# A change to a kernel

A Trainium2 kernel in Tile for eight cores. Each change is traced through the code before it is run; then its result is given, and at the end why.

## The inputs

From the reference program:

~~~python
kernel_name = 'mk_adaln_d1_jaxref_r8_78a280'
~~~

The reference program's inputs, by name, type and shape, before any split over the cores:

~~~text
L0_attn_x: bfloat16 [16, 256, 128]
L0_attn_time_decay: bfloat16 [1, 1, 128]
L0_attn_time_first: bfloat16 [1, 1, 128]
L0_attn_time_mix_k: bfloat16 [1, 1, 128]
L0_attn_time_mix_v: bfloat16 [1, 1, 128]
L0_attn_time_mix_r: bfloat16 [1, 1, 128]
L0_attn_Wk: bfloat16 [128, 128]
L0_attn_Wv: bfloat16 [128, 128]
L0_attn_Wr: bfloat16 [128, 128]
L0_attn_Wo: bfloat16 [128, 128]
L0_ffn_gate_w: bfloat16 [8, 128]
L0_ffn_w1: bfloat16 [8, 512, 128]
L0_ffn_w2: bfloat16 [8, 128, 512]
L0_ffn_w3: bfloat16 [8, 512, 128]
L0_c: bfloat16 [16, 128]
L0_wmod: bfloat16 [128, 768]
~~~

## The kernel

This version passes the check below.

~~~python
from contextlib import ExitStack
import concourse.bass as bass
from concourse.masks import make_identity
from concourse import mybir
F32 = mybir.dt.float32
BF16 = mybir.dt.bfloat16
F16 = mybir.dt.float16
U32 = mybir.dt.uint32
I32 = mybir.dt.int32
ALU = mybir.AluOpType
ACTF = mybir.ActivationFunctionType
AX = mybir.AxisListType
ET = mybir.EngineType
R8 = [list(range(8))]
EIGHT = ("core_a", "core_b", "hbm")
ORDER = """
dum st0 csx vf0 csa rsa0 csr rsb0 csm c2h xh0 c2l W1024 xt0 wt0 modm1 st1 modm2 wa0 vf1 wt1 wt2 wb0 gt0 vf2
wa1 mc0 moda gt1 modc rsa1 vf3 wb1 h0 g1 g2 vf4 mc4 gc0 rsb1 num wa2 W640 k0 xh1 wdx gs0 gc1 wdm wb2 g3 gs1
xt1 g4 sp0 wos gt2 v0 h1 dd0 gc2 ea10 k1 fa20 vcp0 fa10 gs2 ee10 ea20 fe20 r0 fe10 sp1 f2v0 ee20 sb0 nv0 v1
erA0 dd1 d1a0 sa0 erB0 r1 ea11 fa11 d1b0 vcp1 nu0 fe11 fa21 wot na0 ee11 d20 gwt fe21 rcA0 sb1 f2v1 erA1 rcB0
d1a1 ea21 yT0 sa1 woc ee21 nu1 W2944 wo0 erB1 d1b1 gwc x20 nv1 d21 s20 rcA1 rcB1 na1 r2a0 yT1 r2b0 tab xh20
W3328 wo1 x21 W512 xt20 s21 h20 h2f0 r2a1 W1152 A0 r2b1 A1 S0 gate0 xh21 S1 B0 A2 R0L M0 B1 S2 xt21 A3 R0ma
R0mb C1 R0Ln R0ia B2 R0D R0Z1 B3 h2f1 h21 A4 R0E S3 R0ib gate1 R0Z2 M2 R0X S4 A5 R1L R0T1 R0OH R1mb S5 R0T2
W384 A6 R1ib R1ma R0T3 R1Ln S6 A7 R1D R0E1 R1Z1 R1E R0E2 S7 R1Z2 W384 A8 R1ia R0sm M1 R1X S8 A9 R0rs R1T1 R1OH
R0OS R1T2 S9 W384 A10 R0wt M3 wb_mm1 S10 wtp0 R1T3 A11 wb_c1 R1E1 wr0 A12 R1E2 S11 wtd0 R1sm wb_mm0 X02 R1rs
S12 R1OS A13 X03 R1wt B4 wb_c0 wtp1 B5 M4 S13 B6 A14 C5 P0 A15 P1 B7 S14 D0 wr1 P2 S15 D1 wtd1 A16 P3 D2 M6
S16 D3 D4 M5 A17 A18 M7 S17 D5 D6 X04 S18 D7 A19 X05 A20 S19 B8 B9 X06 S20 M8 B10 A21 C9 X07 A22 M10 B11 S21
B12 M9 B13 C11 X100 M12 D8 X101 C13 D9 B14 M11 X102 S22 B15 M13 X103 D10 C14 M15 X104 B16 D11 X105 B17 M14
X106 D12 M16 X107 B18 D13 X110 M17 C18 D14 X111 B19 X112 D15 M18 B20 X113 M19 yb0 B21 X114 A23 C20 X115 ft0
D16 C21 X116 fo0 B22 D17 M20 X117 S23 A24 M21 bc0 B23 C22 D18 M23 S24 A25 B24 S25 D19 M22 A26 C24 B25 D20 S26
M24 A27 B26 C25 D21 A28 S27 M25 B27 out0 C26 D22 M27 A29 S28 B28 D23 M26 S29 D24 A30 C28 A31 B29 S30 M28 D25
S31 M29 B30 D26 yb10 B31 M30 D27 ft10 D28 M31 D29 D30 fo10 D31 bc10 yb11 ft11 fo11 bc11 out10 out11
"""
def input_shard_spec():
    return {
        "L0_attn_x": (EIGHT, None, None),
        "L0_c": (EIGHT, None),
        "L0_ffn_w1": (EIGHT, None, None),
        "L0_ffn_w2": (EIGHT, None, None),
        "L0_ffn_w3": (EIGHT, None, None),
    }
def kernel(tc, ins, outs):
    nc = tc.nc
    V, S, G, T, SP = nc.vector, nc.scalar, nc.gpsimd, nc.tensor, nc.sync
    x_in = ins["L0_attn_x"]
    out = outs[0]
    with (
        ExitStack() as wctx,
        tc.sbuf_pool(name="const", bufs=1) as cp,
        tc.sbuf_pool(name="wts", bufs=1) as wp,
        tc.sbuf_pool(name="att", bufs=2) as ap,
        tc.sbuf_pool(name="moe", bufs=14) as mp,
        tc.psum_pool(name="ps", bufs=2) as pp,
        tc.tile_pool(name="dram", bufs=1, space=bass.MemoryType.DRAM) as dp,
        tc.manual_schedule(engines={ET.PE, ET.Activation, ET.DVE, ET.Pool, ET.SP}),
    ):
        NB = {"A": 2, "K": 2, "R": 3, "Y": 1}
        def bank(tag, dt=F32, n=512):
            return pp.tile([128, n], dt, name="ps" + tag, tag=tag, bufs=NB[tag])
        S.preload_act_table_set("natural_log_exp_and_others")
        x = cp.tile([128, 2, 2, 128], BF16, name="x")
        wl = [wp.tile([128, 512], BF16, name=f"wl{m}") for m in range(3)]
        wq = [wp.tile([128, 128], BF16, name=f"wq{m}") for m in range(4)]
        wmod = wp.tile([128, 768], BF16, name="wmod")
        cT = cp.tile([128, 2], BF16, name="cT")
        vec = [cp.tile([128, 1], BF16, name=f"vec{i}") for i in range(5)]
        gw = wp.tile([8, 128], BF16, name="gw")
        VN = ("time_mix_k", "time_mix_v", "time_mix_r", "time_decay", "time_first")
        def ld_x(q, b):
            q.dma_start(out=x[:, b], in_=x_in[b].rearrange("(p j) c -> p j c", j=2))
        def ld_vec(q, i):
            q.dma_start(out=vec[i][:], in_=ins["L0_attn_" + VN[i]].rearrange("a b c -> c (a b)"))
        def ld_up(q, m, n):
            q.dma_start(out=wl[m][:].rearrange("p (j h) -> p j h", j=4), in_=ins[n][0].rearrange("(p j) h -> p j h", j=4))
        def ld_w(q, i):
            q.dma_start(out=wq[i][:], in_=ins["L0_attn_" + ("Wk", "Wv", "Wr", "Wo")[i]][:, :])
        warm = cp.tile([128, 512], BF16, name="warm")
        V.memset(warm[:], 0.0)
        identf = cp.tile([128, 128], F32, name="identf")
        make_identity(nc, identf[:])
        ident = cp.tile([128, 128], BF16, name="ident")
        V.tensor_copy(ident[:], identf[:])
        epst = cp.tile([128, 1], F32, name="epst")
        V.memset(epst[:], 1e-5)
        wall = [wp.tile([128, 8, 512], BF16, name=f"wall{m}") for m in range(3)]
        cw = wctx.enter_context(tc.collective(replica_groups=R8, shared_outs=[wa[:] for wa in wall], sems=3, stream="w"))
        ld_x(SP, 0)
        S.dma_start(out=cT[:], in_=ins["L0_c"].rearrange("b c -> c b"))
        ld_w(G, 1)
        ld_vec(SP, 0)
        S.dma_start(out=wmod[:], in_=ins["L0_wmod"][:, :])
        ld_w(G, 2)
        ld_up(SP, 0, "L0_ffn_w1")
        ld_w(S, 0)
        ld_x(SP, 1)
        ld_up(G, 1, "L0_ffn_w3")
        ld_vec(SP, 1)
        ld_vec(SP, 2)
        ld_vec(SP, 3)
        ld_vec(SP, 4)
        ld_w(SP, 3)
        SP.dma_start(out=gw[:], in_=ins["L0_ffn_gate_w"][:, :])
        SP.dma_start(out=wl[2][:], in_=ins["L0_ffn_w2"][0])
        nhalf = cp.tile([128, 1], F32, name="nhalf")
        V.memset(nhalf[:], -0.5)
        c38 = cp.tile([128, 1], F32, name="c38")
        V.memset(c38[:], 38.0)
        iotai = cp.tile([128, 8], U32, name="iotai")
        G.iota(iotai[:], pattern=[[1, 8]], base=0, channel_multiplier=0)
        st_ = [{n: ap.tile([128, 257], F32, name=n) for n in ("h", "pr", "sa", "sb")} for _ in range(2)]
        for s in st_:
            for n, v in (("h", 0.0), ("pr", -1e38), ("sa", 0.0), ("sb", 0.0)):
                V.memset(s[n][:, 0:1], v)
        wps = bank("Y")
        def dummy(n, cols=512):
            for _ in range(n):
                T.matmul(wps[:, 0:cols], lhsT=warm[:, 0:128], rhs=warm[:, 0:cols], start=True, stop=True)
        mod = cp.tile([128, 6, 2], F32, name="mod")
        vecf = cp.tile([128, 5], F32, name="vecf")
        wdec = cp.tile([128, 1], F32, name="wdec")
        nu = cp.tile([128, 1], F32, name="nu")
        wA = [wp.tile([128, 128], F32, name=f"wA{i}") for i in range(3)]
        wB = [wp.tile([128, 128], F32, name=f"wB{i}") for i in range(3)]
        def w_a(i):
            wqp = OPS["wqp"]
            S.activation(wA[i][:], wqp[:, i * 128 : (i + 1) * 128], ACTF.Copy, scale=vecf[:, i : i + 1])
        def w_b(i, act):
            wqp = OPS["wqp"]
            if act:
                S.activation(wB[i][:], wqp[:, i * 128 : (i + 1) * 128], ACTF.Copy, scale=om[:, i : i + 1])
                return
            V.tensor_sub(wB[i][:], wqp[:, i * 128 : (i + 1) * 128], wA[i][:])
        def to_f32(i):
            G.tensor_copy(vecf[:, i : i + 1], vec[i][:])
        def ln_stats(b, src):
            s = st_[b]
            st = ap.tile([128, 2, 6], F32, name="st")
            mv = ap.tile([128, 2, 2], F32, name="mv")
            for j in range(2):
                V.bn_stats(st[:, j], src[:, j])
            for j in range(2):
                V.bn_aggr(mv[:, j], st[:, j])
            s["mv"] = mv
        def ln_rs_a(b, pool_pow=False):
            s = st_[b]
            s["rs"] = rs = ap.tile([128, 2], F32, name="rs")
            if pool_pow:
                G.tensor_scalar_add(rs[:], s["mv"][:, :, 1], 1e-5)
            else:
                S.activation(rs[:], s["mv"][:, :, 1], ACTF.Ln, bias=epst[:])
        def ln_rs_b(b, pool_pow=False):
            rs = st_[b]["rs"]
            if pool_pow:
                G.tensor_tensor(rs[:], rs[:], nhalf[:].to_broadcast([128, 2]), ALU.pow)
            else:
                S.activation(rs[:], rs[:], ACTF.Exp, scale=-0.5)
        def ln_nm(b):
            s = st_[b]
            nm = ap.tile([128, 2], F32, name="nm")
            V.scalar_tensor_tensor(nm[:], s["mv"][:, :, 0], -1.0, s["rs"][:], ALU.mult, ALU.mult)
            s["nm"] = nm
        def ln_xh(b, src, act):
            s = st_[b]
            dst = ap.tile([128, 2, 128], F32, name="xh")
            for j in range(2):
                if act:
                    S.activation(dst[:, j], src[:, j], ACTF.Identity, bias=s["nm"][:, j : j + 1], scale=s["rs"][:, j : j + 1])
                else:
                    V.tensor_scalar(dst[:, j], src[:, j], s["mv"][:, j, 0:1], s["rs"][:, j : j + 1], ALU.subtract, ALU.mult)
            s["xh"] = dst
        def xh_t(b):
            s = st_[b]
            s["tp"] = bank("A")
            for j in range(2):
                T.transpose(s["tp"][:, j * 128 : (j + 1) * 128], s["xh"][:, j], identf[:])
        woT = wp.tile([128, 2, 128], F16, name="woT")
        gg = cp.tile([128, 2, 2], F32, name="gg")
        gwT = wp.tile([128, 8], F32, name="gwT")
        wog = cp.tile([128, 2, 128], F32, name="wog")
        def wo_scale():
            for b in range(2):
                S.activation(wog[:, b], wq[3][:], ACTF.Copy, scale=gg[:, 0, b : b + 1])
        wst, wpt = {}, {}
        def gather_t(m):
            pt = bank("R", BF16, 512)
            for j in range(4):
                src = wl[m][:, j * 128 : (j + 1) * 128] if m < 2 else wl[2][:].rearrange("p (q j) -> p j q", j=4)[:, j]
                T.transpose(pt[:, j * 128 : (j + 1) * 128], src, ident[:])
            wpt[m] = pt
        def gather_c(m, act):
            wst[m] = wp.tile([128, 512], BF16, name=f"wst{m}")
            if act:
                S.copy(wst[m][:], wpt[m][:])
            else:
                V.tensor_copy(wst[m][:], wpt[m][:])
        def gather_s(m):
            inc = cw.remote_dma_broadcast_einops(wall[m][:], wst[m][:], remote_sem=cw.sems[m], repeat="R p f -> S p R f")
            cw.wait_inc(cw.sems[m], inc, acquire=[wall[m][:]])
        x2 = cp.tile([128, 2, 2, 128], F32, name="x2")
        def h_(b):
            s = st_[b]
            S.activation(s["h"][:, 1:257].rearrange("c (p j) -> c j p", j=2), s["tp"][:, 0:256].rearrange("c (j p) -> c j p", j=2),
                         ACTF.Identity, bias=mod[:, 0, b : b + 1], scale=mod[:, 1, b : b + 1])
        def proj(b, i):
            s = st_[b]
            if i == 0:
                s["k"] = bank("K")[:, 0:256]
            elif i == 1:
                s["vr"] = bank("R")
            dst = s["k"] if i == 0 else s["vr"][:, (i - 1) * 256 : i * 256]
            T.matmul(dst, lhsT=wA[i][:], rhs=s["h"][:, 1:257], start=True, stop=False)
            T.matmul(dst, lhsT=wB[i][:], rhs=s["h"][:, 0:256], start=False, stop=True)
        def att(n, dt=F32):
            return ap.tile([128, 256], dt, name=n)
        def scan_p(b):
            s = st_[b]
            V.tensor_tensor_scan(s["pr"][:, 1:257], wdec[:].to_broadcast([128, 256]), s["k"], -1e38, ALU.add, ALU.max)
        def dd(b):
            s = st_[b]
            s["d"] = att("d")
            V.tensor_sub(s["d"][:], s["k"], s["pr"][:, 0:256])
        def v_copy(b):
            s = st_[b]
            s["v"] = att("v")
            S.copy(s["v"][:], s["vr"][:, 0:256])
        def scan_b(b):
            s = st_[b]
            V.tensor_tensor_scan(s["sb"][:, 1:257], s["f1"][:], s["f2"][:], 0.0, ALU.mult, ALU.add)
        def f2v_(b, eng):
            s = st_[b]
            s["f2v"] = att("f2v")
            eng.tensor_mul(s["f2v"][:], s["f2"][:], s["v"][:] if "v" in s else s["vr"][:, 0:256])
        def scan_a(b):
            s = st_[b]
            V.tensor_tensor_scan(s["sa"][:, 1:257], s["f1"][:], s["f2v"][:], 0.0, ALU.mult, ALU.add)
        def den2(b):
            s = st_[b]
            V.scalar_tensor_tensor(s["den"][:], s["er"][:], 1.0, s["den"][:], ALU.add, ALU.mult)
        def nv_(b, eng):
            s = st_[b]
            s["nv"] = att("nv")
            eng.tensor_mul(s["nv"][:], s["e2"][:], s["v"][:] if "v" in s else s["vr"][:, 0:256])
        def num_(b, eng):
            s = st_[b]
            s["num"] = att("num")
            eng.tensor_mul(s["num"][:], s["e1"][:], s["sa"][:, 0:256])
        def num_add(b, eng):
            s = st_[b]
            eng.tensor_add(s["num"][:], s["num"][:], s["nv"][:])
        def yT_(b, eng):
            s = st_[b]
            s["yT"] = att("yT", F16)
            eng.tensor_mul(s["yT"][:], s["num"][:], s["den"][:])
        def wo_mm(b):
            s = st_[b]
            s["po"] = bank("A")
            for j in range(2):
                T.matmul(s["po"][:, j * 128 : (j + 1) * 128], lhsT=s["yT"][:].rearrange("d (p j) -> d j p", j=2)[:, j], rhs=woT[:, b], start=True, stop=True)
        def x2_(b):
            V.tensor_add(x2[:, b], st_[b]["po"][:, 0:256].rearrange("p (j c) -> p j c", j=2), x[:, b])
        def gate(b):
            s = st_[b]
            lp = bank("A")
            for j in range(2):
                T.matmul(lp[:, j * 8 : (j + 1) * 8], lhsT=s["h2f"][:, j * 128 : (j + 1) * 128], rhs=gwT[:], start=True, stop=True)
            s["lp"] = lp
        def route_ops(b, exp):
            s = st_[b]
            sh = [128, 2, 2, 8]
            L, Ln, m8 = (ap.tile([128, 2, 8], F32, name=n) for n in ("L", "Ln", "m8"))
            i8 = ap.tile([128, 2, 8], U32, name="i8")
            D, Z, OH, E = (ap.tile(sh, F32, name=n) for n in ("D", "Z", "OH", "E"))
            sm = ap.tile([128, 2, 2], F32, name="sm")
            wt = ap.tile([128, 2, 8], BF16, name="wt")
            s["wt"] = wt
            Lb = L[:].unsqueeze(2).to_broadcast(sh)
            Mb = m8[:, :, 0:2].unsqueeze(3).to_broadcast(sh)
            return {
                "L": lambda: V.tensor_copy(L[:], s["lp"][:, 0:16].rearrange("p (j e) -> p j e", j=2)),
                "ma": lambda: V.max(m8[:, 0], L[:, 0]),
                "mb": lambda: V.max(m8[:, 1], L[:, 1]),
                "D": lambda: V.tensor_sub(D[:], Lb, Mb),
                "E": lambda: V.tensor_scalar(E[:], D[:], 0.0, 1.0 if exp else 0.5, ALU.min, ALU.mult),
                "X": lambda: S.activation(E[:], E[:], ACTF.Exp if exp else ACTF.Tanh),
                "ia": lambda: V.max_index(i8[:, 0], m8[:, 0], L[:, 0]),
                "ib": lambda: V.max_index(i8[:, 1], m8[:, 1], L[:, 1]),
                "Ln": lambda: V.tensor_scalar_mul(Ln[:], L[:], -1.0),
                "Z1": lambda: V.tensor_tensor(Z[:], Ln[:].unsqueeze(2).to_broadcast(sh), Mb, ALU.max),
                "OH": lambda: V.tensor_tensor(OH[:], iotai[:].unsqueeze(1).unsqueeze(1).to_broadcast(sh),
                                              i8[:, :, 0:2].unsqueeze(3).to_broadcast(sh), ALU.is_equal),
                "Z2": lambda: V.scalar_tensor_tensor(Z[:], D[:], 50.0, Z[:], ALU.mult, ALU.add),
                "T1": lambda: V.tensor_scalar(D[:], E[:], -1.0, 1.0, ALU.mult, ALU.add),
                "T2": lambda: V.reciprocal(D[:], D[:]),
                "T3": lambda: V.scalar_tensor_tensor(E[:], E[:], 1.0, D[:], ALU.add, ALU.mult),
                "E1": lambda: V.scalar_tensor_tensor(E[:], Z[:], 0.0, E[:], ALU.is_ge, ALU.mult),
                "E2": lambda: V.scalar_tensor_tensor(E[:, :, 1], OH[:, :, 0], 0.0, E[:, :, 1], ALU.is_equal, ALU.mult),
                "sm": lambda: V.reduce_sum(sm[:], E[:], axis=AX.X),
                "rs": lambda: V.reciprocal(sm[:], sm[:]),
                "OS": lambda: V.tensor_tensor(OH[:], OH[:], sm[:].unsqueeze(3).to_broadcast(sh), ALU.mult),
                "wt": lambda: V.tensor_add(wt[:], OH[:, :, 0], OH[:, :, 1]),
            }
        o = cp.tile([128, 2, 2, 128], BF16, name="o")
        og = [wp.tile([128, 8, 256], BF16, name="og0")]
        oh = [wp.tile([64, 8, 256], BF16, name=f"oh{h}") for h in range(2)]
        wtB = [cp.tile([128, 8, 256], BF16, name=f"wtB{b}") for b in range(2)]
        NPE = 2
        ACT_WB, ACT_GC = (), (1, 2)
        NPOST = 2
        wbs = {}
        def route_mm(i):
            wbs[i] = wb = bank("A")
            for e in range(2):
                for j in range(2):
                    T.matmul(wb[:, e * 256 + j * 128 : e * 256 + (j + 1) * 128],
                             lhsT=st_[0]["wt"][:, j, 2 * i + e : 2 * i + e + 1].to_broadcast([128, 128]), rhs=ident[:], start=True, stop=True)
        def route_c(i):
            S.copy(wtB[0][:, 2 * i : 2 * i + 2], wbs[i][:].rearrange("p (e t) -> p e t", e=2))
        wrs = [ap.tile([8, 256], BF16, name="wr") for _ in range(2)]
        def dram_t(b):
            wbs["t", b] = bank("A", BF16, 512)
            for j in range(2):
                T.transpose(wbs["t", b][0:8, j * 128 : (j + 1) * 128], st_[b]["wt"][:, j], ident[:])
        def dram_c(b):
            V.tensor_copy(wrs[b][:], wbs["t", b][0:8, 0:256])
        def dram_d(b):
            e0 = 2 * NPE if b == 0 else 0
            wd = dp.tile([8, 256], BF16, name=f"wd{b}")
            SP.dma_start(out=wd[e0:8], in_=wrs[b][e0:8])
            SP.dma_start(out=wtB[b][:, e0:8], in_=wd[e0:8].unsqueeze(0).to_broadcast([128, 8 - e0, 256]))
        yacc = {}
        xes = {}
        hsq = {}
        pbs = {}
        sls = {}
        pas = {}
        def tok(t, h):
            return t[:].rearrange("c (j p) -> c j p", j=2)[:, :, h * 64 : (h + 1) * 64]
        def up(tag, w, rhs, e, q, half):
            ps = bank(tag)
            for k in range(4 if half else 2):
                fc = k if half else 2 * q + k
                n = 128 if half else 256
                dst = ps[:, k * n : (k + 1) * n]
                if half:
                    dst = dst.rearrange("f (j p) -> f j p", j=2)
                T.matmul(dst, lhsT=wall[w][:, e, fc * 128 : (fc + 1) * 128], rhs=rhs, start=True, stop=True)
            return ps
        def up_a1(b, e, q):
            h2 = st_[b]["h2"]
            pas[b, e, q] = up("K", 0, tok(h2, q) if b else h2[:], e, q, b)
        def up_a2(b, e, q):
            sl = mp.tile([128, 512], BF16, name="sl")
            S.activation(sl[:], pas[b, e, q][:], ACTF.Silu)
            sls[b, e, q] = sl
        def xe_(b, e):
            xe = mp.tile([128, 256], BF16, name="xe")
            G.tensor_mul(xe[:], wtB[b][:, e], st_[b]["h2"][:])
            xes[b, e] = xe
        def xe_half(e, h):
            xe = mp.tile([128, 2, 64], BF16, name="xeh")
            G.tensor_mul(xe[:], wtB[1][:, e].rearrange("c (j p) -> c j p", j=2)[:, :, h * 64 : (h + 1) * 64], tok(st_[1]["h2"], h))
            xes[1, e, h] = xe
        def up_b(b, e, q):
            if b:
                rhs = xes[1, e, q][:]
            else:
                rhs = (st_[0]["h2"] if e < NPOST else xes[0, e])[:]
            pbs[b, e, q] = up("R", 1, rhs, e, q, b)
        def mult(b, e, q):
            pb, sl = pbs[b, e, q], sls[b, e, q]
            hh = mp.tile([128, 512], BF16, name="hh")
            V.tensor_mul(hh[:], pb[:], sl[:])
            hsq[b, e, q] = hh
        def b_copy(b, e, q):
            bs = mp.tile([128, 512], BF16, name="bs")
            S.copy(bs[:], pbs[b, e, q][:])
            pbs[b, e, q] = bs
        def post_scale(b, e, q):
            hh = hsq[b, e, q]
            h3 = mp.tile([128, 512], BF16, name="h3")
            V.tensor_mul(h3[:].rearrange("p (k t) -> p k t", k=2), hh[:].rearrange("p (k t) -> p k t", k=2),
                         wtB[b][:, e].unsqueeze(1).to_broadcast([128, 2, 256]))
            hsq[b, e, q] = h3
        def down(b, e, q):
            if (e, q) == (0, 0):
                yacc[b] = bank("Y")[:, 0:256]
            for k in range(4 if b else 2):
                fc = k if b else 2 * q + k
                n = 128 if b else 256
                T.matmul(yacc[b][:, q * 128 : (q + 1) * 128] if b else yacc[b], lhsT=wall[2][:, e, fc * 128 : (fc + 1) * 128],
                         rhs=hsq[b, e, q][:, k * n : (k + 1) * n], start=e == 0 and fc == 0, stop=e == 7 and fc == 3)
        def half_y(h):
            yb = mp.tile([128, 128], BF16, name="ybh")
            S.activation(yb[:], yacc[1][:, h * 128 : (h + 1) * 128], ACTF.Copy, scale=gg[:, 1, 1:2])
            OPS["ybh", h] = yb
        def half_t(h):
            OPS["fph", h] = fp = bank("A", BF16, 512)
            for j in range(2):
                T.transpose(fp[h * 64 : (h + 1) * 64, j * 128 : (j + 1) * 128], OPS["ybh", h][:, j * 64 : (j + 1) * 64], ident[:])
        def half_o(h):
            r = slice(h * 64, (h + 1) * 64)
            V.tensor_add(o[r, 1], OPS["fph", h][r, 0:256].rearrange("p (j c) -> p j c", j=2), x2[r, 1])
        def half_s(h):
            co = OPS["co"]
            inc = co.remote_dma_broadcast_einops(oh[h][:], o[h * 64 : (h + 1) * 64, 1].rearrange("p j c -> p (j c)"), remote_sem=co.sems[h], repeat="R p f -> S p R f")
            co.wait_inc(co.sems[h], inc, acquire=[oh[h][:]])
        def half_out(h):
            SP.dma_start(out=out.rearrange("(r b) (p j) c -> b p r (j c)", b=2, j=2)[1][h * 64 : (h + 1) * 64], in_=oh[h][:])
        def finish1(b):
            yb = mp.tile([128, 256], BF16, name="yb")
            S.activation(yb[:], yacc[b], ACTF.Copy, scale=gg[:, 1, b : b + 1])
            st_[b]["yb"] = yb
        def finish_t(b):
            yb = st_[b]["yb"]
            st_[b]["fp"] = fp = bank("A", BF16, 512)
            for j in range(2):
                T.transpose(fp[:, j * 128 : (j + 1) * 128], yb[:, j * 128 : (j + 1) * 128], ident[:])
        def finish_o(b):
            V.tensor_add(o[:, b], st_[b]["fp"][:, 0:256].rearrange("p (j c) -> p j c", j=2), x2[:, b])
        def finish_s(b):
            with tc.collective(replica_groups=R8, shared_outs=[og[b][:]], sems=1, stream=f"o{b}") as cc:
                inc = cc.remote_dma_broadcast_einops(og[b][:], o[:, b].rearrange("p j c -> p (j c)"), remote_sem=cc.sems[0], repeat="R p f -> S p R f")
                cc.wait_inc(cc.sems[0], inc, acquire=[og[b][:]])
        def finish_out(b):
            SP.dma_start(out=out.rearrange("(r b) (p j) c -> b p r (j c)", b=2, j=2)[b], in_=og[b][:])
        nw = cp.tile([128, 1], F32, name="nw")
        om = cp.tile([128, 3], F32, name="om")
        cs = cp.tile([128, 2], F32, name="cs")
        cs2 = cp.tile([128, 2, 2], BF16, name="cs2")
        gsg = cp.tile([128, 2, 2], F32, name="gsg")
        graw = mod[:, 2:6:3]
        OPS = {}
        def mod_mm(r):
            if r[0] == 0:
                OPS["modp"] = bank("K")[:, 0:12].rearrange("p (i b) -> p i b", i=6)
            modp = OPS["modp"]
            for i in r:
                for hl in range(2):
                    T.matmul(modp[:, i], lhsT=wmod[:, i * 128 : (i + 1) * 128], rhs=cs2[:, hl], start=hl == 0, stop=hl == 1)
        def wd_neg():
            G.tensor_copy(nw[:], wdec[:])
            G.tensor_scalar_mul(wdec[:], wdec[:], -1.0)
        def act_exp(t, scale=1.0):
            S.activation(t[:], t[:], ACTF.Exp, scale=scale)
        def wo_t1():
            OPS["wop"] = wop = bank("A")
            for b in range(2):
                T.transpose(wop[:, b * 128 : (b + 1) * 128], wog[:, b], identf[:])
        def gw_t1():
            OPS["gwp"] = gwp = bank("A", BF16, 512)
            T.transpose(gwp[:, 0:8], gw[:], ident[0:8, 0:8])
        def wqp_t(i):
            if i == 0:
                OPS["wqp"] = bank("A", BF16, 512)
            T.transpose(OPS["wqp"][:, i * 128 : (i + 1) * 128], wq[i][:], ident[:])
        OPS.update({
            "dum": lambda: dummy(7),
            "csx": lambda: S.activation(cs[:], cT[:], ACTF.Exp, scale=-1.0),
            "csa": lambda: V.tensor_scalar_add(cs[:], cs[:], 1.0),
            "csr": lambda: V.reciprocal(cs[:], cs[:]),
            "csm": lambda: V.tensor_mul(cs[:], cs[:], cT[:]),
            "c2h": lambda: V.tensor_copy(cs2[:, 0], cs[:]),
            "c2l": lambda: V.tensor_sub(cs2[:, 1], cs[:], cs2[:, 0]),
            "modm1": lambda: mod_mm(range(2)),
            "modm2": lambda: mod_mm(range(2, 6)),
            "mc0": lambda: V.tensor_copy(mod[:, 0], OPS["modp"][:, 0]),
            "moda": lambda: V.tensor_scalar_add(mod[:, 1], OPS["modp"][:, 1], 1.0),
            "modc": lambda: V.tensor_copy(mod[:, 2:6], OPS["modp"][:, 2:6]),
            "mc4": lambda: V.tensor_scalar_add(mod[:, 4], mod[:, 4], 1.0),
            "wdx": lambda: S.activation(wdec[:], vecf[:, 3:4], ACTF.Exp),
            "wdm": wd_neg,
            "num": lambda: G.tensor_scalar_mul(nu[:], vecf[:, 4:5], -1.0),
            "g1": lambda: V.tensor_scalar(gsg[:], graw, 0.0, 2.0, ALU.is_ge, ALU.mult),
            "g2": lambda: V.tensor_scalar(gg[:], graw, 0.25, None, ALU.max),
            "g3": lambda: V.scalar_tensor_tensor(gg[:], graw, -1.0, gg[:], ALU.mult, ALU.max),
            "g4": lambda: V.scalar_tensor_tensor(gg[:], gsg[:], -1.0, gg[:], ALU.add, ALU.mult),
            "wos": wo_scale,
            "wot": wo_t1,
            "woc": lambda: S.copy(woT[:], OPS["wop"][:, 0:256].rearrange("p (b c) -> p b c", b=2)),
            "gwt": gw_t1,
            "gwc": lambda: S.copy(gwT[:], OPS["gwp"][:, 0:8]),
            "tab": lambda: S.preload_act_table_set("silu_and_others"),
        })
        for i in range(5):
            OPS[f"vf{i}"] = lambda i=i: to_f32(i)
        for i in range(3):
            OPS[f"wt{i}"] = lambda i=i: wqp_t(i)
            OPS[f"wa{i}"] = lambda i=i: w_a(i)
            OPS[f"wb{i}"] = lambda i=i: w_b(i, i in ACT_WB)
            OPS[f"om{i}"] = lambda i=i: G.tensor_scalar(om[:, i : i + 1], vecf[:, i : i + 1], -1.0, 1.0, ALU.mult, ALU.add)
            OPS[f"gt{i}"] = lambda i=i: gather_t(i)
            OPS[f"gc{i}"] = lambda i=i: gather_c(i, i in ACT_GC)
            OPS[f"gs{i}"] = lambda i=i: gather_s(i)
        steps = [(0, e, q) for e in range(8) for q in range(2)] + [(1, e, h) for h in range(2) for e in range(8)]
        def batch_ops(b):
            s = st_[b]
            def new(k, dt=F32):
                s[k] = att(k, dt)
                return s[k]
            e_f2v, e_nv, e_nu, e_na, e_d1, e_yT = (
                (G, G, V, G, G, G) if b == 0 else (G, G, G, V, V, V)
            )
            act_xh1, act_ea, act_xh2, pool_r2, exp_rt, act_fa, dve_rc, act_h2f = ((False, False, False, False, False, False, False, False) if b == 0 else (False, True, False, True, False, False, False, False))
            r = {
                "st": lambda: ln_stats(b, x[:, b]),
                "rsa": lambda: ln_rs_a(b),
                "rsb": lambda: ln_rs_b(b),
                "nm": lambda: ln_nm(b),
                "xh": lambda: ln_xh(b, x[:, b], act_xh1),
                "xt": lambda: xh_t(b),
                "h": lambda: h_(b),
                "k": lambda: proj(b, 0),
                "v": lambda: proj(b, 1),
                "r": lambda: proj(b, 2),
                "sp": lambda: scan_p(b),
                "dd": lambda: dd(b),
                "fa1": (lambda: S.activation(new("f1")[:], s["d"][:], ACTF.Relu, bias=nw[:])) if act_fa else lambda: V.tensor_scalar(new("f1")[:], s["d"][:], wdec[:], 0.0, ALU.subtract, ALU.max),
                "fa2": (lambda: S.activation(new("f2")[:], s["d"][:], ACTF.Relu, bias=wdec[:], scale=-1.0)) if act_fa else lambda: V.tensor_scalar(new("f2")[:], s["d"][:], wdec[:], 0.0, ALU.subtract, ALU.min),
                "fe1": lambda: act_exp(s["f1"], -1.0),
                "fe2": lambda: act_exp(s["f2"], -1.0 if act_fa else 1.0),
                "ee1": lambda: act_exp(s["e1"], -1.0),
                "ee2": lambda: act_exp(s["e2"], -1.0 if act_ea else 1.0),
                "erA": lambda: S.activation(new("er")[:], s["vr"][:, 256:512], ACTF.Relu, bias=c38[:]),
                "erB": lambda: S.activation(s["er"][:], s["er"][:], ACTF.Exp, scale=-1.0, bias=c38[:]),
                "vcp": lambda: v_copy(b),
                "sb": lambda: scan_b(b),
                "f2v": lambda: f2v_(b, e_f2v),
                "sa": lambda: scan_a(b),
                "nv": lambda: nv_(b, e_nv),
                "nu": lambda: num_(b, e_nu),
                "na": lambda: num_add(b, e_na),
                "d1a": lambda: e_d1.tensor_mul(new("den")[:], s["e1"][:], s["sb"][:, 0:256]),
                "d1b": lambda: e_d1.tensor_add(s["den"][:], s["den"][:], s["e2"][:]),
                "d2": lambda: den2(b),
                "rcA": lambda: S.activation(s["den"][:], s["den"][:], ACTF.Ln),
                "rcB": (lambda: V.reciprocal(s["den"][:], s["den"][:])) if dve_rc else lambda: act_exp(s["den"], -1.0),
                "yT": lambda: yT_(b, e_yT),
                "wo": lambda: wo_mm(b),
                "x2": lambda: x2_(b),
                "s2": lambda: ln_stats(b, x2[:, b]),
                "r2a": lambda: ln_rs_a(b, pool_r2),
                "r2b": lambda: ln_rs_b(b, pool_r2),
                "nm2": lambda: ln_nm(b),
                "xh2": lambda: ln_xh(b, x2[:, b], act_xh2),
                "xt2": lambda: xh_t(b),
                "h2": lambda: S.activation(ht("h2", BF16)[:], s["tp"][:, 0:256], ACTF.Identity, bias=mod[:, 3, b : b + 1], scale=mod[:, 4, b : b + 1]),
                "h2f": (lambda: S.activation(ht("h2f", F32)[:], s["tp"][:, 0:256], ACTF.Identity, bias=mod[:, 3, b : b + 1], scale=mod[:, 4, b : b + 1])) if act_h2f else lambda: V.tensor_scalar(ht("h2f", F32)[:], s["tp"][:, 0:256], mod[:, 4, b : b + 1], mod[:, 3, b : b + 1], ALU.mult, ALU.add),
                "gate": lambda: gate(b),
                "yb": lambda: finish1(b),
                "ft": lambda: finish_t(b),
                "fo": lambda: finish_o(b),
                "bc": lambda: finish_s(b),
                "out": lambda: finish_out(b),
            }
            def ht(n, dt):
                s[n] = ap.tile([128, 256], dt, name=n)
                return s[n]
            if act_ea:
                r["ea1"] = lambda: S.activation(new("e1")[:], s["d"][:], ACTF.Relu, bias=vecf[:, 4:5])
                r["ea2"] = lambda: S.activation(new("e2")[:], s["d"][:], ACTF.Relu, bias=nu[:], scale=-1.0)
            else:
                r["ea1"] = lambda: V.tensor_scalar(new("e1")[:], s["d"][:], vecf[:, 4:5], 0.0, ALU.add, ALU.max)
                r["ea2"] = lambda: V.tensor_scalar(new("e2")[:], s["d"][:], vecf[:, 4:5], 0.0, ALU.add, ALU.min)
            for k, f in r.items():
                OPS[f"{k}{b}"] = f
            for k, f in route_ops(b, exp_rt).items():
                OPS[f"R{b}{k}"] = f
            for e in range(8 * (b == 0)):
                OPS[f"X{b}{e}"] = lambda e=e: xe_(b, e)
        for b in range(2):
            batch_ops(b)
        for n, t in enumerate(steps):
            OPS[f"A{n}"] = lambda t=t: up_a1(*t)
            OPS[f"S{n}"] = lambda t=t: up_a2(*t)
            OPS[f"B{n}"] = lambda t=t: up_b(*t)
            OPS[f"C{n}"] = lambda t=t: b_copy(*t)
            OPS[f"M{n}"] = lambda t=t: mult(*t)
            OPS[f"P{n}"] = lambda t=t: post_scale(*t)
            OPS[f"D{n}"] = lambda t=t: down(*t)
        for i in range(NPE):
            OPS[f"wb_mm{i}"] = lambda i=i: route_mm(i)
            OPS[f"wb_c{i}"] = lambda i=i: route_c(i)
        for b in range(2):
            OPS[f"wtp{b}"] = lambda b=b: dram_t(b)
            OPS[f"wr{b}"] = lambda b=b: dram_c(b)
            OPS[f"wtd{b}"] = lambda b=b: dram_d(b)
        for h in range(2):
            OPS[f"yb1{h}"] = lambda h=h: half_y(h)
            OPS[f"ft1{h}"] = lambda h=h: half_t(h)
            OPS[f"fo1{h}"] = lambda h=h: half_o(h)
            OPS[f"bc1{h}"] = lambda h=h: half_s(h)
            OPS[f"out1{h}"] = lambda h=h: half_out(h)
            for e in range(8):
                OPS[f"X1{h}{e}"] = lambda h=h, e=e: xe_half(e, h)
        for name in ORDER.split():
            if name[0] == "W":
                dummy(int(name[1:]) // 128, 128)
                continue
            if name == "bc0":
                wctx.close()
            OPS[name]()
            if name == "bc0":
                co = wctx.enter_context(tc.collective(replica_groups=R8, shared_outs=[t[:] for t in oh], sems=2, stream="oh"))
                OPS["co"] = co
        wctx.close()
~~~

## The check

Each version is built for the chip and then run in the instruction-level simulator with its race detector on. The run must end, and the outputs must be finite and agree with the reference within bounds. A version can fail by a data race, a semaphore race, a deadlock, NaN or inf, wrong values, a read of memory that it has not written, or a refusal by the build. The simulator fills memory that was never written with NaN and refuses most reads of bytes that still belong to an earlier tile. Tile gives a tile its slot at its first write; tiles of one tag take their slots in the order in which the code first writes them, while other ready work may be reordered; a deadlock over slots is found when the kernel is built. The race detector takes semaphore waits and drains, with what follows from them, as order. Queue order serves between TensorE's matmuls and transposes, except in the row-tile case below; on another engine it does not order a compute instruction's write after an earlier compute instruction's read, whatever the distance. It also counts as data races, when nothing orders them, two engines on one PSUM bank and 32-partition quadrant, reads included; two matmuls from different row tiles of one tiling mode into one bank and quadrant; and two Pool instructions in which different Q7 cores both read or both write the same 16 partitions, the cores being counted from each operand's start partition. A wait on an engine's compute instruction covers its earlier compute instructions. Most reads of SBUF or PSUM bytes last written under another tensor's name are refused, padding included.

## Change 1, to the kernel above

~~~diff
--- before.py
+++ after.py
@@ -14,22 +14,22 @@
 R8 = [list(range(8))]
 EIGHT = ("core_a", "core_b", "hbm")
 ORDER = """
-dum st0 csx vf0 csa rsa0 csr rsb0 csm c2h xh0 c2l W1024 xt0 wt0 modm1 st1 modm2 wa0 vf1 wt1 wt2 wb0 gt0 vf2
-wa1 mc0 moda gt1 modc rsa1 vf3 wb1 h0 g1 g2 vf4 mc4 gc0 rsb1 num wa2 W640 k0 xh1 wdx gs0 gc1 wdm wb2 g3 gs1
-xt1 g4 sp0 wos gt2 v0 h1 dd0 gc2 ea10 k1 fa20 vcp0 fa10 gs2 ee10 ea20 fe20 r0 fe10 sp1 f2v0 ee20 sb0 nv0 v1
-erA0 dd1 d1a0 sa0 erB0 r1 ea11 fa11 d1b0 vcp1 nu0 fe11 fa21 wot na0 ee11 d20 gwt fe21 rcA0 sb1 f2v1 erA1 rcB0
-d1a1 ea21 yT0 sa1 woc ee21 nu1 W2944 wo0 erB1 d1b1 gwc x20 nv1 d21 s20 rcA1 rcB1 na1 r2a0 yT1 r2b0 tab xh20
-W3328 wo1 x21 W512 xt20 s21 h20 h2f0 r2a1 W1152 A0 r2b1 A1 S0 gate0 xh21 S1 B0 A2 R0L M0 B1 S2 xt21 A3 R0ma
-R0mb C1 R0Ln R0ia B2 R0D R0Z1 B3 h2f1 h21 A4 R0E S3 R0ib gate1 R0Z2 M2 R0X S4 A5 R1L R0T1 R0OH R1mb S5 R0T2
-W384 A6 R1ib R1ma R0T3 R1Ln S6 A7 R1D R0E1 R1Z1 R1E R0E2 S7 R1Z2 W384 A8 R1ia R0sm M1 R1X S8 A9 R0rs R1T1 R1OH
+dum st0 csx vf0 csa rsa0 csr rsb0 csm c2h nm0 c2l xh0 W512 modm1 modm2 mc0 moda gt0 modc wt0 g2 xt0 g1 st1 wa0
+vf1 wt1 om1 wt2 h0 gt1 vf2 g3 mc4 wb0 rsa1 vf3 g4 gc0 k0 wa2 vf4 wb1 gs0 wb2 num rsb1 wdx wos xh1 wdm v0 sp0
+wa1 gc1 xt1 dd0 vcp0 gs1 r0 h1 fa20 ea10 fe20 fa10 ee10 k1 ea20 f2v0 fe10 ee20 sb0 erA0 v1 nv0 sp1 erB0 d1a0
+sa0 r1 vcp1 dd1 d1b0 fa11 gt2 nu0 erA1 fa21 wot d20 fe11 gwt ea21 fe21 na0 ea11 rcA0 sb1 ee11 f2v1 rcB0 d1a1
+woc yT0 ee21 sa1 gc2 nv1 d1b1 erB1 W3200 wo0 x20 gwc nu1 d21 s20 rcA1 gs2 rcB1 na1 r2a0 yT1 r2b0 tab xh20
+W3072 wo1 x21 W512 xt20 s21 h20 h2f0 r2a1 W1152 A0 r2b1 A1 S0 gate0 xh21 S1 B0 A2 R0L M0 B1 S2 xt21 A3 R0ma
+R0Ln C1 R0mb h2f1 B2 B3 h21 R0D A4 R0Z1 R0ia R0E S3 gate1 R0Z2 R0ib M2 R0X S4 A5 R1L R0T1 R0OH R1mb S5 R0T2
+W384 A6 R1ma R1Ln R0T3 R1D S6 A7 R1Z1 R0E1 R1E R1Z2 S7 R0E2 R1ia W384 A8 R1ib R0sm M1 R1X S8 A9 R0rs R1T1 R1OH
 R0OS R1T2 S9 W384 A10 R0wt M3 wb_mm1 S10 wtp0 R1T3 A11 wb_c1 R1E1 wr0 A12 R1E2 S11 wtd0 R1sm wb_mm0 X02 R1rs
-S12 R1OS A13 X03 R1wt B4 wb_c0 wtp1 B5 M4 S13 B6 A14 C5 P0 A15 P1 B7 S14 D0 wr1 P2 S15 D1 wtd1 A16 P3 D2 M6
-S16 D3 D4 M5 A17 A18 M7 S17 D5 D6 X04 S18 D7 A19 X05 A20 S19 B8 B9 X06 S20 M8 B10 A21 C9 X07 A22 M10 B11 S21
-B12 M9 B13 C11 X100 M12 D8 X101 C13 D9 B14 M11 X102 S22 B15 M13 X103 D10 C14 M15 X104 B16 D11 X105 B17 M14
-X106 D12 M16 X107 B18 D13 X110 M17 C18 D14 X111 B19 X112 D15 M18 B20 X113 M19 yb0 B21 X114 A23 C20 X115 ft0
-D16 C21 X116 fo0 B22 D17 M20 X117 S23 A24 M21 bc0 B23 C22 D18 M23 S24 A25 B24 S25 D19 M22 A26 C24 B25 D20 S26
-M24 A27 B26 C25 D21 A28 S27 M25 B27 out0 C26 D22 M27 A29 S28 B28 D23 M26 S29 D24 A30 C28 A31 B29 S30 M28 D25
-S31 M29 B30 D26 yb10 B31 M30 D27 ft10 D28 M31 D29 D30 fo10 D31 bc10 yb11 ft11 fo11 bc11 out10 out11
+S12 R1OS A13 X03 R1wt B4 wb_c0 B5 M4 S13 A14 B6 S14 wtp1 P0 A15 wr1 B7 C5 P1 D0 wtd1 P2 S15 A16 D1 P3 S16 D2
+M6 D3 D4 M5 A17 A18 M7 S17 D5 D6 X04 S18 D7 A19 X05 A20 S19 B8 B9 X06 S20 M8 B10 A21 C9 X07 A22 M10 B11 S21
+B12 X100 M9 B13 C11 X101 M12 D8 S22 X102 D9 B14 M11 X103 C13 B15 X104 D10 C14 M15 X105 D11 B16 X106 B17 M13
+X107 C16 D12 M14 X110 B18 M17 D13 X111 C18 B19 X112 M16 D14 C19 X113 B20 M18 D15 X114 M20 B21 X115 yb0 A23
+X116 B22 M19 S23 D16 X117 M21 D17 C22 A24 B23 S24 M22 D18 A25 C23 B24 D19 S25 M23 A26 B25 C24 D20 A27 C25 M24
+B26 S27 ft0 M25 D21 D22 S26 fo0 B27 D23 C26 bc0 M27 A28 yb10 A29 S28 B28 M26 ft10 D24 S29 M28 A30 B29 S30 fo10
+A31 D25 M29 S31 bc10 B30 D26 M30 B31 D27 D28 M31 out0 D29 D30 D31 yb11 ft11 out10 fo11 bc11 out11
 """
 def input_shard_spec():
     return {
@@ -304,7 +304,7 @@
         oh = [wp.tile([64, 8, 256], BF16, name=f"oh{h}") for h in range(2)]
         wtB = [cp.tile([128, 8, 256], BF16, name=f"wtB{b}") for b in range(2)]
         NPE = 2
-        ACT_WB, ACT_GC = (), (1, 2)
+        ACT_WB, ACT_GC = (1,), (1, 2)
         NPOST = 2
         wbs = {}
         def route_mm(i):
@@ -498,9 +498,9 @@
                 s[k] = att(k, dt)
                 return s[k]
             e_f2v, e_nv, e_nu, e_na, e_d1, e_yT = (
-                (G, G, V, G, G, G) if b == 0 else (G, G, G, V, V, V)
+                (G, G, G, G, G, G) if b == 0 else (G, G, G, V, V, V)
             )
-            act_xh1, act_ea, act_xh2, pool_r2, exp_rt, act_fa, dve_rc, act_h2f = ((False, False, False, False, False, False, False, False) if b == 0 else (False, True, False, True, False, False, False, False))
+            act_xh1, act_ea, act_xh2, pool_r2, exp_rt, act_fa, dve_rc, act_h2f = ((True, False, False, False, False, False, False, False) if b == 0 else (False, False, False, True, False, False, False, False))
             r = {
                 "st": lambda: ln_stats(b, x[:, b]),
                 "rsa": lambda: ln_rs_a(b),
~~~

### Trace

**Step 1. The hunks.**
- ORDER, attention part: the trace order of the prologue changes. `nm0` and `om1` are new, and `wa0`, `wa1`, `wa2`, `wb*`, `gt*`, `gc*`, `xt*` and `v0` move. This touches `wA`, `wB`, `om`, `nm`, `wqp` (PSUM tag A), `wpt` and `vr` (tag R), `modp` and `k` (tag K).
- ORDER, expert part: `C16`, `C19` and `C23` appear in new places, and `M`, `D`, `X`, `yb10`, `ft0`, `bc0`, `out0` move. This touches tags `sl`, `hh`, `bs`, `xe`, `xeh`, banks A, K, R, Y, and the semaphores of `o0` and `oh`.
- `ACT_WB = (1,)`: `w_b(1, True)` now runs on ScalarE and reads `om[:, 1:2]`.
- `e_nu` for batch 0 goes from `V` to `G`.
- `act_xh1` becomes True for batch 0, and `act_ea` becomes False for batch 1.

**Step 2. `act_xh1` for batch 0.** `ln_xh` then reads `bias=s["nm"][:, j : j + 1]`. Who writes it? `ln_nm(0)` does, and the order reads `rsb0 csm c2h nm0 c2l xh0`, so `rs`, `mv` and `nm` all exist first. The affine gives rs·x − mean·rs, the same value as the subtract-multiply form. Both the scale and the bias are [128,1] SBUF columns, which an ACTIVATE accepts.

**Step 3. `ACT_WB` and `om1`.** `OPS["om1"]` writes `om[:, 1:2]` from `vecf[:, 1:2]` on GpSimd, SBUF to SBUF. The order is `vf1 wt1 om1 ... wb1`. `w_b` reads `wqp` columns 128 to 256, which `wt1` wrote, and scales by 1 − mix. That equals `wqp - wA[1]` up to rounding, and it does not need `wA[1]`. So `wb1` standing ahead of `wa1` is harmless to `wB[1]`. It leaves open who needs `wA[1]` itself.

**Step 4. `wA` and `wB` before each projection.** `proj` issues `T.matmul(dst, lhsT=wA[i][:], rhs=s["h"][:, 1:257], start=True, stop=False)` and then the `wB[i]` one. Each i is taken in trace order.
- i = 0: `wa0` closes the first line and `wb0` comes in the second, ahead of `k0`. Both operands are written.
- i = 1: the second line ends `... num rsb1 wdx wos xh1 wdm v0 sp0` and the third begins `wa1 gc1 xt1`. `v0` is `proj(0, 1)`, whose stationary operand is `wA[1]`.
- i = 2: `wa2 ... wb2` come well before `r0`.

Is there any other writer of `wA[1]` ahead of `v0`? The only line that stores to `wA` is in `w_a`: `S.activation(wA[i][:], ...)`. `w_a(1)` is called only by `OPS["wa1"]`, and the name `wa1` occurs once in the new ORDER, after `v0`. The old order had `wa1 mc0 moda`, far before `v0`. The tiles are distinct, `name=f"wA{i}"`, so `wa0` and `wa2` do not fill these bytes.

**Step 5. Could the dependency tracker repair that order?** The final loop is `for name in ORDER.split(): ... OPS[name]()`, so the matmul is traced before the store. A store traced later is a write after that read, so it can only be made to wait for the matmul; it never feeds it. Every engine used is listed in `manual_schedule`, and no printed line reorders `wa1` ahead. When the first `v0` matmul reads `wA[1]`, nothing has written it: 128×128 fp32 without a value, and not even a slot, since a slot comes at the first write. The result goes into `vr[:, 0:256]`, so `vcp0`, `f2v0`, `nv0` and all of batch 0 would carry it. `v1` comes after `wa1` and is sound.

**Step 6. PSUM tags in the prologue.** Tag A, two slots: `wqp` (at `wt0`), `tp` of `xt0`, then `xt1`. The third needs one of the two released; `h0`, the last reader of `tp` of `xt0`, stands in the second line, well before `xt1`, so no cycle forms. Tag R, three slots: `gt0`, `gt1`, `vr` of batch 0, then `v1` and `gt2`, for which `gc0` and `gc1` free two slots. Both copies come earlier. Tag K: `modp`, `k0`, then `k1`, for which `modc` has freed a slot.

**Step 7. The modulation and gate scalars.** `modm1 modm2 mc0 moda ... modc` come before `g2` and `g1`, which read `mod[:, 2:6:3]`. `g3`, `g4` follow, then `wos`. `g3` needs `g2`; `g4` needs `g1` and `g3`. `mc4` is after `modc`. The order holds. `h0` follows `xt0`, `mc0` and `moda`.

**Step 8. `act_ea` and `e_nu`.** For batch 1, `ea11` and `ea21` become `V.tensor_scalar` with max and min, and `ee2` takes scale 1.0, because `-1.0 if act_ea else 1.0` follows the flag. The signs agree: exp(min(d+u,0)). `nu` from `num` is left unread, which is harmless. `nu0` on GpSimd multiplies `e1` by `sa[:, 0:256]`, both in SBUF, after `ee10` and `sa0`.

**Step 9. Expert part, new copies.** `b_copy` must fall between B and M. `C16` follows `B16` and precedes `M16`; `C19` follows `B19` and precedes `M19`; `C23` follows `B23` and precedes `M23`. The multiplies then read SBUF `bs`. `D13` follows `M13`, and `D16` follows `M16`. The one-slot tag Y: `yacc[1]` is first written at `D16`, after `yb0`, the last reader of `yacc[0]`. `yb10` follows `D23`.

**Step 10. Collectives.** `gs2` precedes `bc0`, where `wctx.close()` runs, and `co` is opened before `bc10`. `out0` follows `bc0`, and `out10` and `out11` follow `bc10` and `bc11`. No increment lacks its wait.

**Step 11. Weighing.** The one fault is in step 4: `v0` reads `wA[1]` before its only writer `wa1`, certain on every schedule because it is fixed by trace order. It is met early, before any expert work. The forecast is a refused read of unwritten memory. NaN is the next reading, if the bytes were instead passed into the matmul, and a build stop over a tile without a slot is a further one.

Verdict before the run: it reads memory that it has not written, or goes out of bounds (chance of passing: 3 in 100).

### Result

The version read memory that it had not written, or went out of bounds.

~~~text
concourse.bass_interp.WorkerFailure: Worker process crashed during simulation: 1 (exit code 1), 2 (exit code 1), 3 (exit code 1), 4 (exit code 1), 5 (exit code 1), 6 (exit code 1), 7 (exit code 1), 8 (exit code 1)
Worker 1 raised RuntimeError: Attempt to read data for sbuf tensor wA1_192 (id: 45) accessed memory that's uninitialized
(The other workers' errors are in this exception's `raised`, and on stderr.)
~~~

## Trying a fix

Step 4 of the trace found this fault. The `wA_192` of the message is a tile of the `wA` list; by that step it is `wA[1]`, read by the matmul of `v0` ahead of its only writer, `wa1`. The same error stopped workers 1 to 8. The repair traces `wa1` before `v0`.

~~~diff
--- before.py
+++ after.py
@@ -16,6 +16,6 @@
 ORDER = """
 dum st0 csx vf0 csa rsa0 csr rsb0 csm c2h nm0 c2l xh0 W512 modm1 modm2 mc0 moda gt0 modc wt0 g2 xt0 g1 st1 wa0
-vf1 wt1 om1 wt2 h0 gt1 vf2 g3 mc4 wb0 rsa1 vf3 g4 gc0 k0 wa2 vf4 wb1 gs0 wb2 num rsb1 wdx wos xh1 wdm v0 sp0
-wa1 gc1 xt1 dd0 vcp0 gs1 r0 h1 fa20 ea10 fe20 fa10 ee10 k1 ea20 f2v0 fe10 ee20 sb0 erA0 v1 nv0 sp1 erB0 d1a0
+vf1 wt1 om1 wt2 h0 gt1 vf2 g3 mc4 wb0 rsa1 vf3 g4 gc0 k0 wa2 vf4 wb1 gs0 wb2 num rsb1 wdx wos xh1 wdm wa1 v0 sp0
+gc1 xt1 dd0 vcp0 gs1 r0 h1 fa20 ea10 fe20 fa10 ee10 k1 ea20 f2v0 fe10 ee20 sb0 erA0 v1 nv0 sp1 erB0 d1a0
 sa0 r1 vcp1 dd1 d1b0 fa11 gt2 nu0 erA1 fa21 wot d20 fe11 gwt ea21 fe21 na0 ea11 rcA0 sb1 ee11 f2v1 rcB0 d1a1
 woc yT0 ee21 sa1 gc2 nv1 d1b1 erB1 W3200 wo0 x20 gwc nu1 d21 s20 rcA1 gs2 rcB1 na1 r2a0 yT1 r2b0 tab xh20
~~~

`wa1` now stores `wA[1]` before `v0`, and its inputs from `vf1` and `wt1` are ready. It still precedes `wot`, so the `wqp` slot is released in time. A recount of the two A, two K, three R and one Y banks finds each reuse after its last reader. The swapped `S27` and `S26` follow their matmuls, and every copy precedes its multiply. No tile is added. A hidden second fault remains possible, but none was found. Chance of passing: 90 in 100.

The patched version passed the check.

The run confirms that `wa1` before `v0` suffices; the patched version was not run on a chip. It cures the fault, adding no order beyond the weight's own dependence, and gives up only the late place of `wa1`. Two readings of the message were wrong: it says "sbuf tensor wA1_192", not `wA_192`, and it prints that error for worker 1 only; the other workers show just exit code 1.

## Why change 1 failed

The rule comes from the code and the message: a matmul's SBUF operand needs a writer traced before its first reader. The original kernel, with the same `proj` lines, was protected by `wa1 mc0 moda`, long before its `v0`.

A chip would be harmed too: batch 0's v is the sum of a `wA[1]` product and a `wB[1]` product, and the first would be `h` multiplied by whatever lay in those bytes, since nothing had put `Wv` scaled by the mix there (not run).

The trace in hindsight. Step 4 decided it, and step 5 closed the way out through the dependency tracker; both hold.

Step 5's "not even a slot" is overstated: the version built, and the simulator's read was made at a placed SBUF tensor whose bytes were unwritten.

The result settles both doubts left in step 11: the read was refused before any NaN spread, and the build did not stop over the tile. The trace named no second fault, and the patched version showed none. It keeps the `om1` path of step 3, the bank order of step 6 and the new copies of step 9, so these passed together, though no run tested one of them alone.

To carry over. When a hand-written trace order is shuffled, check for each tile that the bytes each operation reads are still stored by an operation standing before it. Look hardest where an alternative path, as in `wb1` here, has dropped the read that used to come first.
